# A change to a kernel

A Trainium2 kernel in Tile for eight cores. Each change is traced through the code before it is run; then its result is given, and at the end why.

## The inputs

From the reference program:

~~~python
kernel_name = 'mk_pixart_resid_d1_seqx_r4_7ef65d'
~~~

The reference program's inputs, by name, type and shape, before any split over the cores:

~~~text
x: bfloat16 [16, 128, 256]
ctx_1024: bfloat16 [16, 128, 256]
cond_1024: bfloat16 [16, 256]
L0_xcond_ln1_w: bfloat16 [256]
L0_xcond_ln1_b: bfloat16 [256]
L0_xcond_ln2_w: bfloat16 [256]
L0_xcond_ln2_b: bfloat16 [256]
L0_xcond_Wq: bfloat16 [1024, 256]
L0_xcond_Wkv: bfloat16 [2048, 256]
L0_xcond_Wo: bfloat16 [256, 1024]
L0_ffn_router_DE: bfloat16 [256, 8]
L0_ffn_w1_eDF: bfloat16 [8, 256, 704]
L0_ffn_w3_eDF: bfloat16 [8, 256, 704]
L0_ffn_w2_eFD: bfloat16 [8, 704, 256]
L0_ffn_ws1_DF: bfloat16 [256, 704]
L0_ffn_ws3_DF: bfloat16 [256, 704]
L0_ffn_ws2_FD: bfloat16 [704, 256]
~~~

## The kernel

This version passes the check below.

~~~python
import concourse.bass as bass
import concourse.tile as tile
from concourse import mybir
from concourse.libnrt import PhysicalAddress, get_dma_mask_from_physical, logical_to_physical_core_id
F32 = mybir.dt.float32
F16 = mybir.dt.float16
BF = mybir.dt.bfloat16
U32 = mybir.dt.uint32
I32 = mybir.dt.int32
ALU = mybir.AluOpType
ACT = mybir.ActivationFunctionType
AX = mybir.AxisListType
PSUM = bass.MemoryType.PSUM
ET = mybir.EngineType
B3 = ("core_a", "core_b", "hbm")
NF = 6
FT = 704 - 5 * 128
CAP = 64
def engines_to_root(arm, rank):
    core, root = (logical_to_physical_core_id(arm.logical - arm.logical % 8 + r, arm.node_id_4) for r in (rank, 0))
    return get_dma_mask_from_physical(core, root)
def nrow(c):
    return 128 if c < 5 else FT
def wchunk(w13, d, j, c):
    return w13[:, d, j * 768 + c * 128 : j * 768 + c * 128 + nrow(c)]
def input_shard_spec():
    return {
        "x": (B3, None, None),
        "ctx_1024": (B3, None, None),
        "cond_1024": (B3, None),
    }
def kernel(tc: tile.TileContext, ins: dict, outs: list) -> None:
    nc = tc.nc
    x, ctx, cond = ins["x"], ins["ctx_1024"], ins["cond_1024"]
    out = outs[0]
    with (
        tc.tile_pool(name="w", bufs=1) as wp,
        tc.tile_pool(name="sb", bufs=2) as sb,
        tc.tile_pool(name="s3", bufs=4) as s3,
        tc.tile_pool(name="pb", bufs=4, space=PSUM) as pb,
    ):
        xin = wp.tile([128, 2, 256], BF, name="xin")
        cin = wp.tile([128, 2, 256], BF, name="cin")
        cb = wp.tile([128, 392], BF, name="cb_s")
        cf = wp.tile([128, 136], F32, name="cf_s")
        ci = wp.tile([128, 8 * CAP], F16, name="ci_s")
        pvr = wp.tile([4, 256], BF, name="pvr")
        pvs = wp.tile([2, 256], BF, name="pvs")
        wqT = wp.tile([128, 2, 1024], BF, name="wqT")
        wkvT = wp.tile([128, 2, 2048], BF, name="wkvT")
        woT = wp.tile([128, 8, 256], BF, name="woT")
        rt = wp.tile([128, 2, 8], BF, name="rt")
        pieces = [slice(2, 5, 2), slice(8, 13, 2), slice(6, 15, 8), slice(3, 6, 2), slice(9, 14, 2), slice(7, 16, 8)]
        units = [list(range(16))[p] for p in pieces]
        ev = [wp.tile([128, len(u), 256], BF, name=f"ev{i}") for i, u in enumerate(units)]
        res = [wp.tile([128, 256], BF, name=f"res{b}") for b in range(2)]
        nc.sync.dma_start(out=xin[:], in_=x[:, :, :].rearrange("b p d -> p b d"))
        nc.sync.dma_start(out=cin[:], in_=ctx[:, :, :].rearrange("b p d -> p b d"))
        nc.gpsimd.dma_start(out=pvr[2:4, :], in_=cond[:, :])
        ln = [ins["L0_xcond_" + n][:].rearrange("(o d) -> o d", o=1) for n in ("ln2_w", "ln2_b", "ln1_w", "ln1_b")]
        nc.scalar.dma_start(out=pvr[1:2, :], in_=ln[1])
        nc.gpsimd.dma_start(out=pvr[0:1, :], in_=ln[0])
        diff = wp.tile([128, 128], F32, name="diff")
        nc.gpsimd.iota(diff[:], [[1, 128]], base=0, channel_multiplier=-1, allow_small_or_imprecise_dtypes=True)
        for i in range(2):
            nc.gpsimd.dma_start(out=pvs[i : i + 1, :], in_=ln[2 + i])
        wkv_d = ins["L0_xcond_Wkv"]
        wq_d = ins["L0_xcond_Wq"]
        for g in range(2):
            rows = slice(g * 512, g * 512 + 512)
            nc.sync.dma_start_transpose(out=wqT[:, :, rows], in_=wq_d[rows, :])
            nc.sync.dma_start_transpose(out=wkvT[:, :, rows], in_=wkv_d[rows, :])
        nc.sync.dma_start_transpose(out=wkvT[:, :, 1024:2048], in_=wkv_d[1024:2048, :])
        nc.sync.dma_start_transpose(out=woT[:], in_=ins["L0_xcond_Wo"][:, :])
        identb, ltb, onesb, e64 = cb[:, 0:128], cb[:, 128:256], cb[:, 256:384], cb[:, 384:392]
        identf, iota8 = cf[:, 0:128], cf[:, 128:136]
        vv = nc.vector
        wu = wp.tile([128, 128], BF, name="wu")
        vv.memset(wu[:], 0.0)
        vv.memset(onesb, 1.0)
        mhalf = wp.tile([128, 2], F32, name="mhalf")
        vv.memset(mhalf[:], -0.5)
        va = wp.tile([128, 4, 16, 65], BF, name="va")
        vv.memset(va[:, :, :, 64:65], 1.0)
        W13, W2 = {}, {}
        for e in [8, 0, 1, 2, 3, 4, 5, 6, 7]:
            w13 = wp.tile([128, 2, 1472], BF, name=f"w13_{e}")
            w2 = wp.tile([128, NF, 256], BF, name=f"w2_{e}")
            if e < 8:
                s1, s3_, s2 = ins["L0_ffn_w1_eDF"][e], ins["L0_ffn_w3_eDF"][e], ins["L0_ffn_w2_eFD"][e]
            else:
                s1, s3_, s2 = ins["L0_ffn_ws1_DF"][:, :], ins["L0_ffn_ws3_DF"][:, :], ins["L0_ffn_ws2_FD"][:, :]
            nc.sync.dma_start(out=w13[:, :, 0:704], in_=s1.rearrange("(t p) f -> p t f", p=128))
            nc.sync.dma_start(out=w13[:, :, 768:1472], in_=s3_.rearrange("(t p) f -> p t f", p=128))
            vv.memset(w2[FT:128, 5, :], 0.0)
            if e < 8:
                nc.sync.dma_start(out=w2[:, 0:5, :], in_=s2[0:640, :].rearrange("(t p) d -> p t d", p=128))
                nc.sync.dma_start(out=w2[0:FT, 5, :], in_=s2[640:704, :])
            W13[e], W2[e] = w13, w2
        hss = [wp.tile([128, NF, 128], BF, name=f"hss{b}") for b in range(2)]
        hTs = [wp.tile([128, NF, CAP], BF, name=f"hT{i}") for i in range(4)]
        for t in hss + hTs:
            vv.memset(t[FT:128, 5, :], 0.0)
        rtf = wp.tile([128, 2, 8], F32, name="rtf")
        lnf = wp.tile([128, 2, 4], F32, name="lnf")
        lnc = wp.tile([128, 2, 2], F32, name="lnc")
        lsc = wp.tile([128, 2, 2], F32, name="lsc")
        lbi = wp.tile([128, 2, 2], F32, name="lbi")
        kvT = [wp.tile([128, 2, 256], BF, name=f"kvT{b}") for b in range(2)]
        qT = [wp.tile([128, 8, 128], BF, name=f"qT{b}") for b in range(2)]
        kT = [wp.tile([128, 8, 256], BF, name=f"kT{b}") for b in range(2)]
        x2 = [wp.tile([128, 256], F32, name=f"x2_{b}") for b in range(2)]
        xn = [wp.tile([128, 256], BF, name=f"xn{b}") for b in range(2)]
        xnT = [wp.tile([128, 2, 128], BF, name=f"xnT{b}") for b in range(2)]
        mask = [wp.tile([128, 8], BF, name=f"mask{b}") for b in range(2)]
        Dg = [wp.tile([128, 8 * CAP], BF, name=f"Dg{b}") for b in range(2)]
        DT = [wp.tile([128, 4, 128], BF, name=f"DT{b}") for b in range(2)]
        on = [wp.tile([128, 16, 64], BF, name=f"on{b}") for b in range(2)]
        rcs = wp.tile([128, 32], F32, name="rcs")
        rtc = wp.tile([128, 2, 8], F32, name="rtc")
        vcopy, acopy = vv.tensor_copy, nc.scalar.copy
        wue = wp.tile([128, 1], BF, name="wue")
        def warm(n):
            for i in range(n):
                nc.tensor.matmul(pwu[:], wu[:], wu[:], start=True, stop=True)
        def transp(dst3, srcs, eng):
            p = pb.tile([128, 8, 128], BF, tag="pb", name="tp")
            for i, s in enumerate(srcs):
                nc.tensor.transpose(p[:, i, :], s, identb)
            eng(dst3, p[:, 0 : len(srcs), :])
        def ln_stat(b):
            sts = [s3.tile([128, 6], F32, name=f"st{j}") for j in range(2)]
            return sts, [lambda j=j: vv.bn_stats(sts[j][:], (cin, xin)[j][:, b, :]) for j in range(2)]
        def ln_rstd(sts):
            mv = s3.tile([128, 2, 2], F32, name="mv")
            t = s3.tile([128, 2], F32, name="rst")
            r = s3.tile([128, 2], F32, name="r")
            for j in (1, 0):
                vv.bn_aggr(mv[:, j, :], sts[j][:])
            for j, (mul, add) in ((1, (1.0 + 1e-5, 1e-10)), (0, (1.0, 1e-5))):
                vv.tensor_scalar(t[:, j : j + 1], mv[:, j, 1:2], mul, add, ALU.mult, ALU.add)
            nc.gpsimd.tensor_tensor(r[:], t[:], mhalf[:], ALU.pow)
            return mv, r
        def ln_first():
            mv = s3.tile([128, 2, 2], F32, name="mv")
            t = s3.tile([128, 2], F32, name="rst")
            r = s3.tile([128, 2], F32, name="r")
            for j, src in ((1, xin), (0, cin)):
                st = s3.tile([128, 6], F32, name=f"st{j}")
                vv.bn_stats(st[:], src[:, 0, :])
                vv.bn_aggr(mv[:, j, :], st[:])
                if j:
                    vv.tensor_scalar(t[:, 1:2], mv[:, 1, 1:2], 1.0 + 1e-5, 1e-10, ALU.mult, ALU.add)
                else:
                    vv.tensor_scalar(t[:, 0:1], mv[:, 0, 1:2], 1e-5, None, ALU.add)
                nc.gpsimd.tensor_tensor(r[:, j : j + 1], t[:, j : j + 1], mhalf[:, 0:1], ALU.pow)
            return mv, r
        def ln_norm(b, j, z):
            mv, r = z
            n = s3.tile([128, 256], BF, name="n")
            vv.tensor_scalar(n[:], (cin, xin)[j][:, b, :], mv[:, j, 0:1], r[:, j : j + 1], ALU.subtract, ALU.mult)
            return b, j, n
        def ln_T(z, engs="va"):
            b, j, n = z
            if engs == "vv":
                p = pb.tile([128, 2, 128], BF, tag="pb", name="tpk")
                ps_ = [p[:, d, :] for d in range(2)]
            else:
                ps_ = [pb.tile([128, 128], BF, tag="pb", name=f"tpk{d}")[:] for d in range(2)]
            for d in range(2):
                nc.tensor.transpose(ps_[d], n[:, d * 128 : d * 128 + 128], identb)
            for d in range(2):
                sc = lnc[:, d, 0:1] if j == 0 else lsc[:, b, d : d + 1]
                bi = lnc[:, d, 1:2] if j == 0 else lbi[:, b, d : d + 1]
                dst = kvT[b][:, d, j * 128 : j * 128 + 128]
                if engs[d] == "v":
                    vv.tensor_scalar(dst, ps_[d], sc, bi, ALU.mult, ALU.add)
                else:
                    nc.scalar.activation(dst, ps_[d], ACT.Identity, bias=bi, scale=sc)
        def proj_q(b, u, eng):
            p = pb.tile([128, 4, 128], F32, tag="pb", name="pq")
            for i in range(4):
                t = u * 4 + i
                for d in range(2):
                    nc.tensor.matmul(p[:, i, :], wqT[:, d, t * 128 : t * 128 + 128], kvT[b][:, d, 128:256], start=d == 0, stop=d == 1)
            eng(qT[b][:, u * 4 : u * 4 + 4, :], p[:])
        def proj_k(b, u, eng):
            p = pb.tile([128, 2, 256], F32, tag="pb", name="pk")
            for i in range(2):
                t = u * 2 + i
                for d in range(2):
                    nc.tensor.matmul(p[:, i, :], wkvT[:, d, t * 128 : t * 128 + 128], kvT[b][:, d, :], start=d == 0, stop=d == 1)
            eng(kT[b][:, u * 2 : u * 2 + 2, :], p[:])
        def proj_v(b, j, g, eng):
            p = pb.tile([128, 512], F32, tag="pb", name="pv_")
            for d in range(2):
                nc.tensor.matmul(p[:], kvT[b][:, d, j * 128 : j * 128 + 128], wkvT[:, d, 1024 + g * 512 : 1536 + g * 512], start=d == 0, stop=d == 1)
            eng(va[:, b * 2 + j, g * 8 : g * 8 + 8, 0:64], p[:].rearrange("p (h f) -> p h f", f=64))
        pa_cm = tc.tile_pool(name="pa", bufs=2, space=PSUM)
        pa = pa_cm.__enter__()
        pwu = pa.tile([128, 128], F32, tag="pa", name="pwu")
        PTs = {}
        def S(b, g):
            ps = pa.tile([128, 2, 2, 2, 128], F32, tag="pa", name="ps")
            for i in range(2):
                t = g * 2 + i
                for kt in range(2):
                    for par in range(2):
                        rows = slice(par * 64, par * 64 + 64)
                        nc.tensor.matmul(ps[:, par, i, kt, :], kT[b][rows, t, kt * 128 : kt * 128 + 128], qT[b][rows, t, :], start=True, stop=True)
            PT = s3.tile([128, 2, 2, 2, 128], BF, tag="PT", name="PT")
            nc.scalar.activation(PT[:], ps[:], ACT.Exp, scale=0.125)
            PTs[b, g] = PT
        def AV(b, *gs):
            pos_ = []
            for g in gs:
                PT = PTs.pop((b, g))
                po = pb.tile([128, 4, 65], F32, tag="pb", name="po")
                for h in range(4):
                    for kt in range(2):
                        nc.tensor.matmul(po[:, h, :], PT[:, h % 2, h // 2, kt, :], va[:, b * 2 + kt, g * 4 + h, :], start=kt == 0, stop=kt == 1)
                pos_.append(po)
            rc = [rcs[:, b * 16 + g * 4 : b * 16 + g * 4 + 4].unsqueeze(2) for g in gs]
            for r, po in zip(rc, pos_):
                vv.reciprocal(r, po[:, :, 64:65])
            for r, po, g in zip(rc, pos_, gs):
                vv.tensor_tensor(on[b][:, g * 4 : g * 4 + 4, :], po[:, :, 0:64], r.broadcast_to([128, 4, 64]), ALU.mult)
        ots = {}
        def on_T(b, half, eng=None):
            if half == 0:
                ots[b] = sb.tile([128, 8, 128], BF, tag="ot", name="ot")
            onf = on[b][:].rearrange("p h f -> p (h f)")
            transp(ots[b][:, half * 4 : half * 4 + 4, :], [onf[:, t * 128 : t * 128 + 128] for t in range(half * 4, half * 4 + 4)], eng or vcopy)
        mvs, rs, rhs_ = {}, {}, {}
        def postA(b):
            ot = ots[b]
            pw = pb.tile([128, 256], F32, tag="pb", name="pw")
            for t in range(8):
                nc.tensor.matmul(pw[:], ot[:, t, :], woT[:, t, :], start=t == 0, stop=t == 7)
            vv.tensor_tensor(x2[b][:], pw[:], xin[:, b, :], ALU.add)
        def postStat(b):
            st = s3.tile([128, 6], F32, name="st0")
            vv.bn_stats(st[:], x2[b][:])
            mv = s3.tile([128, 2], F32, name="mv2")
            vv.bn_aggr(mv[:], st[:])
            r = s3.tile([128, 2], F32, name="r")
            t = s3.tile([128, 1], F32, name="rst1")
            vv.tensor_scalar(t[:], mv[:, 1:2], 1e-5, None, ALU.add)
            nc.gpsimd.tensor_tensor(r[:, 0:1], t[:], mhalf[:, 0:1], ALU.pow)
            nc.gpsimd.tensor_scalar(r[:, 1:2], r[:, 0:1], 0.5, None, ALU.mult)
            mvs[b], rs[b] = mv, r
        def postN(b):
            vv.tensor_scalar(xn[b][:], x2[b][:], mvs[b][:, 0:1], rs[b][:, 0:1], ALU.subtract, ALU.mult)
        def postNT(b):
            p = (pb if b else pc_).tile([128, 2, 128], BF, tag="pb" if b else "h", name=f"tpn{b}")
            for d in range(2):
                nc.tensor.transpose(p[:, d, :], xn[b][:, d * 128 : d * 128 + 128], identb)
            nc.scalar.copy(xnT[b][:], p[:])
        xfTs = {}
        def postB(b):
            xfT = sb.tile([128, 2, 128], F32, tag="xfT", name="xfT")
            p = pc_.tile([128, 2, 128], F32, tag="h", name="tpf")
            for d in range(2):
                nc.tensor.transpose(p[:, d, :], x2[b][:, d * 128 : d * 128 + 128], identf)
            acopy(xfT[:], p[:])
            xfTs[b] = xfT
        m8s, ths = {}, {}
        def postC(b):
            xfT = xfTs[b]
            pr = pc_.tile([128, 8], F32, tag="h", name="pr")
            for d in range(2):
                nc.tensor.matmul(pr[:], xfT[:, d, :], rtc[:, d, :], start=d == 0, stop=d == 1)
            m8 = sb.tile([128, 8], F32, name="m8")
            vv.max(m8[:], pr[:])
            vv.tensor_scalar(mask[b][:], pr[:], m8[:, 0:1], None, ALU.is_equal)
            m8s[b] = m8
        def postG(b):
            th = sb.tile([128, 1], F32, name="th")
            nc.scalar.activation(th[:], m8s[b][:, 0:1], ACT.Tanh, scale=rs[b][:, 1:2])
            ths[b] = th
        def postD(b):
            pc = pb.tile([128, 8], F32, tag="pb", name="pc")
            nc.tensor.matmul(pc[:], onesb, e64, start=True, stop=False)
            if b == 1:
                nc.tensor.matmul(pc[:], onesb, mask[0][:], start=False, stop=False)
            nc.tensor.matmul(pc[:], ltb, mask[b][:], start=False, stop=True)
            gt = sb.tile([128, 1], F32, name="gt")
            vv.tensor_scalar(gt[:], ths[b][:], 0.5, 0.5, ALU.mult, ALU.add)
            junk = sb.tile([128, 8], F32, name="junk")
            slot = sb.tile([128, 1], F32, name="slot")
            vv.scalar_tensor_tensor(junk[:], pc[:], 1.0, mask[b][:], ALU.mult, ALU.mult, accum_out=slot[:])
            vv.tensor_scalar(Dg[b][:], ci[:], slot[:], gt[:], ALU.is_equal, ALU.mult)
        def postE(b):
            p = pc_.tile([128, 4, 128], BF, tag="h", name="tpd")
            for q in range(4):
                nc.tensor.transpose(p[:, q, :], Dg[b][:, q * 128 : q * 128 + 128], identb)
            vv.tensor_scalar(DT[b][:], p[:], 0.0, None, ALU.is_gt)
        def up(e, rhs, c0, k, n, dst, late=False):
            m = min(k, 5 - c0) * n
            p1 = pc_.tile([128, 512], F32, tag="h", name="p1")
            p3 = pc_.tile([128, 512], F32, tag="h", name="p3") if m else None
            for j, p in enumerate((p1, p3)):
                for c in range(c0, c0 + k):
                    if c < 5 or j == 0:
                        for d in range(2):
                            w = wchunk(W13[e], d, j, c) if c < 5 else W13[e][:, d, 640:768]
                            nc.tensor.matmul(p[:, (c - c0) * n : (c - c0 + 1) * n], w, rhs(d), start=d == 0, stop=d == 1)
            s = s3.tile([128, 512], BF, tag="s", name="s")
            def silu():
                nc.scalar.activation(s[:, 0 : k * n], p1[:, 0 : k * n], ACT.Silu)
            def mul():
                if m:
                    vv.tensor_tensor(dst[:, 0:m], s[:, 0:m], p3[:, 0:m], ALU.mult)
                if m < k * n:
                    vv.tensor_tensor(dst[0:FT, m : m + n], s[0:FT, m : m + n], p1[FT:128, m : m + n], ALU.mult)
            if late:
                return silu, mul
            silu()
            return mul
        def pair_tails(e):
            nc.gpsimd.tensor_copy(W13[e][:, :, 704:768], W13[e][:, :, 1408:1472])
        def h_shared(b, c0, k, late=False):
            return up(8, lambda d: xnT[b][:, d, :], c0, k, 128, hss[b][:, c0 : c0 + k, :].rearrange("p c t -> p (c t)"), late)
        started = set()
        HALF = slice(0, 128), slice(128, 256)
        def w2_shared(b, cs, col=slice(0, 256), stop=False):
            for c in cs:
                nc.tensor.matmul((acc[b] if b == 0 else acc1[col.start])[:], hss[b][:, c, :], W2[8][:, c, col], start=(b, col.start) not in started, stop=stop and c == cs[-1])
                started.add((b, col.start))
        hts, acc1 = {}, {}
        def h_exp(e):
            hts[e] = hTs[e % 4]
            return up(e, lambda d: xgT[d][:, e * CAP : e * CAP + CAP], 0, NF, CAP, hts[e][:].rearrange("p c t -> p (c t)"))
        ops = {}
        def w2_exp(e):
            q, i = e // 2, e % 2
            if i == 0:
                ops[q] = pb.tile([128, 2, 128], F32, tag="pb", name="oT")
            for d in range(2):
                for c in range(NF):
                    nc.tensor.matmul(ops[q][:, d, i * CAP : i * CAP + CAP], W2[e][:, c, d * 128 : d * 128 + 128], hts[e][:, c, :], start=c == 0, stop=c == NF - 1)
        def oT_copy(q, eng2=None):
            oTs = sb.tile([128, 2, 128], BF, tag="oTs", name="oTs")
            if eng2:
                vcopy(oTs[:, 0, :], ops[q][:, 0, :])
                eng2(oTs[:, 1, :], ops[q][:, 1, :])
            else:
                vcopy(oTs[:], ops[q][:])
            ops[q] = oTs
        def scat(q):
            oTs = ops[q]
            p = pb.tile([128, 2, 128], BF, tag="pb", name="otp")
            for d in range(2):
                nc.tensor.transpose(p[:, d, :], oTs[:, d, :], identb)
            o = s3.tile([128, 256], BF, tag="osc", name="o")
            vcopy(o[:], p[:].rearrange("p d t -> p (d t)"))
            ops[q] = o
        def scat2(q, b, col=slice(0, 256)):
            nc.tensor.matmul((acc[b] if b == 0 else acc1[col.start])[:], DT[b][:, q, :], ops[q][:, col], start=(b, col.start) not in started, stop=b == 0 and q == 3)
            started.add((b, col.start))
        with tc.manual_schedule(engines={ET.PE, ET.Activation, ET.DVE, ET.Pool}):
            nc.scalar.activation(wue[:], wu[:, 0:1], ACT.Exp)
            vv.tensor_scalar(identb, diff[:], 0.0, None, ALU.is_equal)
            z0 = ln_first()
            nc.gpsimd.dma_start(out=rt[:], in_=ins["L0_ffn_router_DE"][:, :].rearrange("(t p) e -> p t e", p=128))
            pvp = pa.tile([128, 2, 4], BF, tag="pa", name="pvp")
            warm(30)
            for d in range(2):
                nc.tensor.transpose(pvp[:, d, :], pvr[:, d * 128 : d * 128 + 128], identb[0:4, 0:4])
            acopy(lnf[:], pvp[:])
            def ln2(b):
                vv.scalar_tensor_tensor(lsc[:, b, :], lnf[:, :, 2 + b], 1.0, lnf[:, :, 0], ALU.add, ALU.mult)
                vv.scalar_tensor_tensor(lbi[:, b, :], lnf[:, :, 2 + b], 1.0, lnf[:, :, 1], ALU.add, ALU.mult)
                vv.tensor_add(lbi[:, b, :], lbi[:, b, :], lnf[:, :, 2 + b])
            nx0 = ln_norm(0, 1, z0)
            st1, stats1 = ln_stat(1)
            stats1[1]()
            ln2(0)
            nc0 = ln_norm(0, 0, z0)
            warm(5)
            ln_T(nx0)
            stats1[0]()
            warm(2)
            pvq = pa.tile([128, 2, 2], BF, tag="pa", name="pvq")
            for d in range(2):
                nc.tensor.transpose(pvq[:, d, :], pvs[:, d * 128 : d * 128 + 128], identb[0:2, 0:2])
            acopy(lnc[:], pvq[:])
            warm(2)
            ln_T(nc0)
            z1 = ln_rstd(st1)
            ln2(1)
            proj_q(0, 0, acopy)
            proj_k(0, 0, vcopy)
            ws2 = ins["L0_ffn_ws2_FD"]
            for c, t in enumerate(ev):
                nc.gpsimd.dma_start(out=W2[8][0 : nrow(c), c, :], in_=ws2[c * 128 : c * 128 + nrow(c), :])
                nc.gpsimd.memset(t[:], 0.0)
            nc.gpsimd.iota(ci[:], [[1, 8 * CAP]], base=0, channel_multiplier=0, allow_small_or_imprecise_dtypes=True)
            nc.gpsimd.tensor_scalar(ltb, diff[:], 0.0, None, ALU.is_gt)
            nc.gpsimd.tensor_scalar(identf, diff[:], 0.0, None, ALU.is_equal)
            nc.gpsimd.iota(iota8, [[1, 8]], base=0, channel_multiplier=0, allow_small_or_imprecise_dtypes=True)
            nc.gpsimd.tensor_scalar(e64, iota8, CAP / 128.0, None, ALU.mult)
            pair_tails(8)
            proj_k(0, 1, acopy)
            proj_q(0, 1, acopy)
            S(0, 0)
            S(0, 1)
            nx1 = ln_norm(1, 1, z1)
            nc1 = ln_norm(1, 0, z1)
            proj_k(0, 2, vcopy)
            ln_T(nx1, "vv")
            proj_k(0, 3, vcopy)
            ln_T(nc1, "vv")
            S(0, 2)
            proj_v(0, 0, 0, acopy)
            proj_v(0, 1, 0, vcopy)
            S(0, 3)
            proj_v(0, 0, 1, acopy)
            proj_v(0, 1, 1, vcopy)
            AV(0, 0, 1)
            proj_q(1, 0, acopy)
            proj_k(1, 0, vcopy)
            AV(0, 2)
            proj_k(1, 1, acopy)
            on_T(0, 0)
            AV(0, 3)
            proj_q(1, 1, acopy)
            prt = pb.tile([128, 8], F32, tag="pb", name="prt")
            for d in range(2):
                nc.tensor.matmul(prt[:], onesb, rt[:, d, :], start=d == 0, stop=d == 1)
            vcopy(rtf[:], rt[:])
            for d in range(2):
                vv.scalar_tensor_tensor(rtc[:, d, :], prt[:], -1.0 / 256, rtf[:, d, :], ALU.mult, ALU.add)
            S(1, 0)
            S(1, 1)
            proj_k(1, 2, vcopy)
            proj_k(1, 3, vcopy)
            on_T(0, 1)
            proj_v(1, 0, 0, acopy)
            S(1, 2)
            S(1, 3)
            pa_cm.__exit__(None, None, None)
            pc_cm = tc.tile_pool(name="pc", bufs=4, space=PSUM)
            pc_ = pc_cm.__enter__()
            postA(0)
            proj_v(1, 1, 0, vcopy)
            postStat(0)
            proj_v(1, 0, 1, acopy)
            proj_v(1, 1, 1, acopy)
            AV(1, 0, 1)
            postB(0)
            postN(0)
            AV(1, 2, 3)
            postC(0)
            postNT(0)
            on_T(1, 0, acopy)
            postG(0)
            nc.scalar.activation(wue[:], wu[:, 0:1], ACT.Silu)
            on_T(1, 1)
            xgT = [wp.tile([128, 8 * CAP], BF, name=f"xgT{d}") for d in range(2)]
            def gather(b):
                for d in range(2):
                    nc.tensor.matmul(pg[d][:], xn[b][:, d * 128 : d * 128 + 128], Dg[b][:], start=b == 0, stop=b == 1)
            m1 = h_shared(0, 0, 2)
            postD(0)
            postA(1)
            postStat(1)
            for e in range(8):
                pair_tails(e)
            m2 = h_shared(0, 2, 2)
            m1()
            postB(1)
            pg = [pb.tile([128, 512], F32, tag="pb", name=f"pg{d}") for d in range(2)]
            gather(0)
            m2()
            postN(1)
            postC(1)
            s3_, m3 = h_shared(0, 4, 2, late=True)
            postG(1)
            s3_()
            postNT(1)
            postD(1)
            m3()
            postE(0)
            acc = [pb.tile([128, 256], F32, tag="pb", name="acc0")]
            w2_shared(0, (0, 1))
            gather(1)
            s1_, m1 = h_shared(1, 0, 2, late=True)
            for c0, c1 in ((0, 128), (128, 512)):
                vcopy(xgT[0][:, c0:c1], pg[0][:, c0:c1])
                acopy(xgT[1][:, c0:c1], pg[1][:, c0:c1])
            s1_()
            m1()
            gd = sb.tile([128, 32], F32, name="gd")
            gcnt = sb.tile([128, 1], F32, name="gcnt")
            gj = sb.tile([128, 32], F32, name="gj")
            gcb = sb.tile([128, 1], BF, name="gcb")
            c9 = sb.tile([128, 9], F32, name="c9")
            tot = sb.tile([128, 1], F32, name="tot")
            n8 = sb.tile([128, 1], F32, name="n8")
            bad = wp.tile([128, 1], I32, name="bad")
            def guard1():
                vv.tensor_scalar(gd[:], rcs[:], 1e-25, None, ALU.is_ge)
                vv.scalar_tensor_tensor(gj[:], rcs[:], 1e25, gd[:], ALU.is_le, ALU.mult, accum_out=gcnt[:])
                vcopy(gcb[:], gcnt[:])
            def guard2():
                pk_ = pb.tile([128, 9], F32, tag="pb", name="pk_")
                for b in range(2):
                    nc.tensor.matmul(pk_[:, 0:8], onesb, mask[b][:], start=b == 0, stop=b == 1)
                nc.tensor.matmul(pk_[:, 8:9], onesb, gcb[:], start=True, stop=True)
                vcopy(c9[:], pk_[:])
            def guard3():
                vv.tensor_reduce(tot[:], c9[:], axis=AX.X, op=ALU.add)
                vv.tensor_scalar(c9[:, 0:8], c9[:, 0:8], float(CAP), None, ALU.is_le)
                vv.tensor_reduce(n8[:], c9[:, 0:8], axis=AX.X, op=ALU.add)
                vv.scalar_tensor_tensor(tot[:], n8[:], 65536.0, tot[:], ALU.mult, ALU.add)
                vv.tensor_scalar(bad[:], tot[:], 8 * 65536.0 + 4352.0, None, ALU.not_equal)
            for q in range(4):
                a, b = 2 * q, 2 * q + 1
                m = h_exp(a)
                if q > 1:
                    scat2(q - 2, 0)
                if q:
                    w2_exp(a - 1)
                m()
                if q:
                    oT_copy(q - 1)
                m = h_exp(b)
                if q == 0:
                    w2_shared(0, (2, 3))
                w2_exp(a)
                m()
                if q:
                    scat(q - 1)
                else:
                    guard1()
                if q == 1:
                    guard2()
                if q == 2:
                    guard3()
            w2_shared(0, (4, 5))
            bv = nc.values_load(bad[0:1, 0:1], min_val=0, max_val=1, skip_runtime_bounds_check_because="is_not_equal writes 0 or 1")
            w2_exp(7)
            oT_copy(3)
            scat2(2, 0)
            postE(1)
            m2 = h_shared(1, 4, 2)
            scat(3)
            m1 = h_shared(1, 2, 2)
            m2()
            scat2(3, 0)
            vv.tensor_tensor(res[0][:], acc[0][:], x2[0][:], ALU.add)
            m1()
        with tc.collective(replica_groups=[list(range(8))], shared_outs=[t[:] for t in ev], sems=len(ev)) as cc:
            def send(arm, b, col):
                rank = arm.logical % 8
                root = logical_to_physical_core_id(arm.logical - rank, arm.node_id_4)
                pa_ = PhysicalAddress.from_phys(root, node_id=arm.node_id_4)
                (i,) = [i for i, u in enumerate(units) if rank * 2 + b in u]
                cc.remote_dma(
                    ev[i][:, units[i].index(rank * 2 + b), col], res[b][:, col], remote_sem=cc.sems[i], pid=pa_.pnc, routing_id=pa_.rid,
                    dma_engine_mask=engines_to_root(arm, rank),
                )
            def sends():
                for arm in tc.SwitchCoreId([ET.Pool], n=128):
                    if arm.logical % 8:
                        send(arm, 0, slice(0, 256))
                        for col in HALF:
                            send(arm, 1, col)
            for arm in tc.SwitchCoreId([ET.Pool], n=128):
                if arm.logical % 8 == 0:
                    cc.wait_entry_barrier(synchronizes=[t[:] for t in ev])
                    for i, u in enumerate(units):
                        n = sum(bin(engines_to_root(arm, k // 2)).count("1") << k % 2 for k in u)
                        cc.wait_inc(cc.sems[i], n, acquire=[ev[i][:]])
            dst = out[:, :, :].rearrange("n p d -> p n d")
            for p, t in zip(pieces, ev):
                nc.sync.dma_start(out=dst[:, p, :], in_=t[:])
            with tc.If(bv, preferred_fallthrough_block=False) as cmp:
                fallback(tc, sb, s3, pc_, pb, xin, qT, kT, va, woT, rtf, iota8, identb, identf, mhalf, W13, W2, x2, xn, xnT, on, res)
                cc.rebase()
                sends()
            with cmp.Else():
                cc.rebase()
                with tc.manual_schedule(engines={ET.PE, ET.Activation, ET.DVE}):
                    for col in HALF:
                        acc1[col.start] = pc_.tile([128, 128], F32, tag="h", name="acc1")
                        for q in range(4):
                            scat2(q, 1, col)
                        w2_shared(1, (0, 1, 4, 5), col)
                    for col in HALF:
                        w2_shared(1, (2, 3), col, stop=True)
                        vv.tensor_tensor(res[1][:, col], acc1[col.start][:], x2[1][:, col], ALU.add)
                sends()
            pc_cm.__exit__(None, None, None)
        for b in range(2):
            nc.gpsimd.dma_start(out=dst[:, b, :], in_=res[b][:])
def fallback(tc, sb, s3, pc_, pb, xin, qT, kT, va, woT, rtf, iota8, identb, identf, mhalf, W13, W2, x2, xn, xnT, on, res):
    nc = tc.nc
    vv = nc.vector
    gm = [sb.tile([128, 8], F32, name=f"f_gm{b}") for b in range(2)]
    for b in range(2):
        for g in range(4):
            ps = [pc_.tile([128, 2, 256], F32, tag="h", name=f"f_ps{par}") for par in range(2)]
            for i in range(2):
                for par in range(2):
                    t = g * 2 + i
                    rows = slice(par * 64, par * 64 + 64)
                    nc.tensor.matmul(ps[par][:, i, :], qT[b][rows, t, :], kT[b][rows, t, :], start=True, stop=True)
            nm = sb.tile([128, 2, 2], F32, name="f_nm")
            for par in range(2):
                vv.tensor_reduce(nm[:, par, :], ps[par][:], axis=AX.X, op=ALU.max)
            nm2 = sb.tile([128, 2, 2], F32, name="f_nm2")
            vv.tensor_scalar(nm2[:], nm[:], -0.125, None, ALU.mult)
            P = s3.tile([128, 4, 256], BF, tag="PT", name="f_P")
            for i in range(2):
                for par in range(2):
                    nc.scalar.activation(P[:, i * 2 + par, :], ps[par][:, i, :], ACT.Exp, bias=nm2[:, par, i : i + 1], scale=0.125)
            pt = pb.tile([128, 8, 128], BF, tag="pb", name="f_pt")
            for h in range(4):
                for kt in range(2):
                    nc.tensor.transpose(pt[:, h * 2 + kt, :], P[:, h, kt * 128 : kt * 128 + 128], identb)
            PT = s3.tile([128, 8, 128], BF, tag="PT", name="f_PT")
            vv.tensor_copy(PT[:], pt[:])
            po = pb.tile([128, 4, 65], F32, tag="pb", name="f_po")
            for h in range(4):
                for kt in range(2):
                    nc.tensor.matmul(po[:, h, :], PT[:, h * 2 + kt, :], va[:, b * 2 + kt, g * 4 + h, :], start=kt == 0, stop=kt == 1)
            rc = sb.tile([128, 4, 1], F32, name="f_rc")
            vv.reciprocal(rc[:], po[:, :, 64:65])
            vv.tensor_tensor(on[b][:, g * 4 : g * 4 + 4, :], po[:, :, 0:64], rc[:].broadcast_to([128, 4, 64]), ALU.mult)
        onf = on[b][:].rearrange("p h f -> p (h f)")
        p = pb.tile([128, 8, 128], BF, tag="pb", name="f_tp")
        for t in range(8):
            nc.tensor.transpose(p[:, t, :], onf[:, t * 128 : t * 128 + 128], identb)
        ot = sb.tile([128, 8, 128], BF, tag="ot", name="f_ot")
        vv.tensor_copy(ot[:], p[:])
        pw = pb.tile([128, 256], F32, tag="pb", name="f_pw")
        for t in range(8):
            nc.tensor.matmul(pw[:], ot[:, t, :], woT[:, t, :], start=t == 0, stop=t == 7)
        vv.tensor_tensor(x2[b][:], pw[:], xin[:, b, :], ALU.add)
        st = sb.tile([128, 6], F32, name="f_st")
        vv.bn_stats(st[:], x2[b][:])
        mv = sb.tile([128, 2], F32, name="f_mv")
        vv.bn_aggr(mv[:], st[:])
        t_ = sb.tile([128, 1], F32, name="f_t")
        r = sb.tile([128, 1], F32, name="f_r")
        vv.tensor_scalar(t_[:], mv[:, 1:2], 1e-5, None, ALU.add)
        nc.gpsimd.tensor_tensor(r[:], t_[:], mhalf[:, 0:1], ALU.pow)
        xf = sb.tile([128, 256], F32, tag="xf", name="f_xf")
        vv.tensor_scalar(xf[:], x2[b][:], mv[:, 0:1], r[:], ALU.subtract, ALU.mult)
        vv.tensor_copy(xn[b][:], xf[:])
        p = pb.tile([128, 2, 128], F32, tag="pb", name="f_tpf")
        for d in range(2):
            nc.tensor.transpose(p[:, d, :], xf[:, d * 128 : d * 128 + 128], identf)
        xfT = sb.tile([128, 2, 128], F32, tag="xfT", name="f_xfT")
        vv.tensor_copy(xfT[:], p[:])
        vv.tensor_copy(xnT[b][:], p[:])
        pr = pb.tile([128, 8], F32, tag="pb", name="f_pr")
        for d in range(2):
            nc.tensor.matmul(pr[:], xfT[:, d, :], rtf[:, d, :], start=d == 0, stop=d == 1)
        m8 = sb.tile([128, 8], F32, name="f_m8")
        vv.max(m8[:], pr[:])
        ix = sb.tile([128, 8], U32, name="f_ix")
        vv.max_index(ix[:], m8[:], pr[:])
        ixf = sb.tile([128, 1], F32, name="f_ixf")
        vv.tensor_copy(ixf[:], ix[:, 0:1])
        th = sb.tile([128, 1], F32, name="f_th")
        nc.scalar.activation(th[:], m8[:, 0:1], ACT.Tanh, scale=0.5)
        gt = sb.tile([128, 1], F32, name="f_gt")
        vv.tensor_scalar(gt[:], th[:], 0.5, 0.5, ALU.mult, ALU.add)
        vv.tensor_scalar(gm[b][:], iota8, ixf[:], gt[:], ALU.is_equal, ALU.mult)
    for e in [8] + list(range(8)):
        for b in range(2):
            if e == 8:
                xg = xnT[b]
            else:
                g_ = sb.tile([128, 256], BF, tag="o", name="f_g")
                vv.tensor_scalar(g_[:], xn[b][:], gm[b][:, e : e + 1], None, ALU.mult)
                p = pb.tile([128, 2, 128], BF, tag="pb", name="f_tpg")
                for d in range(2):
                    nc.tensor.transpose(p[:, d, :], g_[:, d * 128 : d * 128 + 128], identb)
                xg = sb.tile([128, 2, 128], BF, tag="oTs", name="f_xg")
                vv.tensor_copy(xg[:], p[:])
            hT = sb.tile([128, NF, 128], BF, tag="hTs", name="f_hT")
            for c0, k in ((0, 4), (4, 2)):
                ph = [pc_.tile([128, 512], F32, tag="h", name=f"f_ph{j}") for j in range(2)]
                s = s3.tile([128, 512], BF, tag="s", name="f_s")
                for c in range(c0, c0 + k):
                    n, cs = nrow(c), slice((c - c0) * 128, (c - c0 + 1) * 128)
                    for j in range(2):
                        for d in range(2):
                            nc.tensor.matmul(ph[j][0:n, cs], wchunk(W13[e], d, j, c), xg[:, d, :], start=d == 0, stop=d == 1)
                    nc.scalar.activation(s[0:n, cs], ph[0][0:n, cs], ACT.Silu)
                    vv.tensor_tensor(hT[0:n, c, :], s[0:n, cs], ph[1][0:n, cs], ALU.mult)
            pf = pb.tile([128, 256], F32, tag="pb", name="f_pf")
            for c in range(NF):
                nc.tensor.matmul(pf[:], hT[0 : nrow(c), c, :], W2[e][0 : nrow(c), c, :], start=c == 0, stop=c == NF - 1)
            vv.tensor_add(x2[b][:], x2[b][:], pf[:])
    for b in range(2):
        vv.tensor_copy(res[b][:], x2[b][:])
~~~

## The check

Each version is built for the chip and then run in the instruction-level simulator with its race detector on. The run must end, and the outputs must be finite and agree with the reference within bounds. A version can fail by a data race, a semaphore race, a deadlock, NaN or inf, wrong values, a read of memory that it has not written, or a refusal by the build. The simulator fills memory that was never written with NaN and refuses most reads of bytes that still belong to an earlier tile. Tile gives a tile its slot at its first write; tiles of one tag take their slots in the order in which the code first writes them, while other ready work may be reordered; a deadlock over slots is found when the kernel is built.

## Change 1, to the kernel above

~~~diff
--- before.py
+++ after.py
@@ -12,13 +12,15 @@
 AX = mybir.AxisListType
 PSUM = bass.MemoryType.PSUM
 ET = mybir.EngineType
-B3 = ("core_a", "core_b", "hbm")
+B3 = ("core_b", "core_a", "hbm")
 NF = 6
 FT = 704 - 5 * 128
 CAP = 64
 def engines_to_root(arm, rank):
     core, root = (logical_to_physical_core_id(arm.logical - arm.logical % 8 + r, arm.node_id_4) for r in (rank, 0))
     return get_dma_mask_from_physical(core, root)
+def shard(rank):
+    return 4 * (rank >> 1 & 1) + 2 * (rank >> 2) + (rank & 1)
 def nrow(c):
     return 128 if c < 5 else FT
 def wchunk(w13, d, j, c):
@@ -50,7 +52,7 @@
         wkvT = wp.tile([128, 2, 2048], BF, name="wkvT")
         woT = wp.tile([128, 8, 256], BF, name="woT")
         rt = wp.tile([128, 2, 8], BF, name="rt")
-        pieces = [slice(2, 5, 2), slice(8, 13, 2), slice(6, 15, 8), slice(3, 6, 2), slice(9, 14, 2), slice(7, 16, 8)]
+        pieces = [slice(2, 10, 2), slice(10, 16, 2), slice(3, 11, 2), slice(11, 16, 2)]
         units = [list(range(16))[p] for p in pieces]
         ev = [wp.tile([128, len(u), 256], BF, name=f"ev{i}") for i, u in enumerate(units)]
         res = [wp.tile([128, 256], BF, name=f"res{b}") for b in range(2)]
@@ -556,9 +558,10 @@
                 rank = arm.logical % 8
                 root = logical_to_physical_core_id(arm.logical - rank, arm.node_id_4)
                 pa_ = PhysicalAddress.from_phys(root, node_id=arm.node_id_4)
-                (i,) = [i for i, u in enumerate(units) if rank * 2 + b in u]
+                n = shard(rank) * 2 + b
+                (i,) = [i for i, u in enumerate(units) if n in u]
                 cc.remote_dma(
-                    ev[i][:, units[i].index(rank * 2 + b), col], res[b][:, col], remote_sem=cc.sems[i], pid=pa_.pnc, routing_id=pa_.rid,
+                    ev[i][:, units[i].index(n), col], res[b][:, col], remote_sem=cc.sems[i], pid=pa_.pnc, routing_id=pa_.rid,
                     dma_engine_mask=engines_to_root(arm, rank),
                 )
             def sends():
@@ -571,7 +574,7 @@
                 if arm.logical % 8 == 0:
                     cc.wait_entry_barrier(synchronizes=[t[:] for t in ev])
                     for i, u in enumerate(units):
-                        n = sum(bin(engines_to_root(arm, k // 2)).count("1") << k % 2 for k in u)
+                        n = sum(bin(engines_to_root(arm, r)).count("1") << b for r in range(1, 8) for b in range(2) if shard(r) * 2 + b in u)
                         cc.wait_inc(cc.sems[i], n, acquire=[ev[i][:]])
             dst = out[:, :, :].rearrange("n p d -> p n d")
             for p, t in zip(pieces, ev):
~~~

### Trace

1. The diff, hunk by hunk.
   - `B3` changes from `("core_a", "core_b", "hbm")` to `("core_b", "core_a", "hbm")`: the major two axes of the split of `x`, `ctx_1024` and `cond_1024` are swapped.
   - New `shard(rank)`: host-side integer arithmetic.
   - `pieces` goes from six slices to four. `units`, the list `ev` (tiles `ev0`..`ev3`), the `sems=len(ev)` count and every loop over `ev` follow.
   - `send`: the output index is `n = shard(rank) * 2 + b` instead of `rank * 2 + b`.
   - The root's wait count is summed over `r` and `b` with a `shard(r) * 2 + b in u` filter.

2. Does `shard` match the new axis order? In the passing code rank r held shard r under order (a, b, h), so with three axes of size two a = r>>2, b = r>>1 & 1, h = r & 1. With b major the index is 4b + 2a + h, and `4 * (rank >> 1 & 1) + 2 * (rank >> 2) + (rank & 1)` is that, since `>>` binds tighter than `&`. Values for r = 0..7: 0, 1, 4, 5, 2, 3, 6, 7. This is a permutation, and rank 0 keeps shard 0, so the root's own `dst[:, b, :]` for b = 0, 1 remains right.

3. Do the pieces cover the output? `slice(2, 10, 2)` gives 2, 4, 6, 8; `slice(10, 16, 2)` gives 10, 12, 14; `slice(3, 11, 2)` gives 3, 5, 7, 9; `slice(11, 16, 2)` gives 11, 13, 15. Together that is 2..15, each once. The `ev` shapes are [128, 4, 256], [128, 3, 256], [128, 4, 256], [128, 3, 256]. The total is still 14 rows of 512 B per partition, so no SBUF growth arises. `dst[:, p, :]` has the same shapes, so the four output DMAs are well formed.

4. Do sends and waits agree? Sender r = 1: n = 2 lands in `ev0` index 0, and n = 3 in `ev2` index 0. Sender r = 4: shard 2, n = 4 and 5, giving `ev0` index 1 and `ev2` index 1. Sender r = 2: shard 4, n = 8 and 9, giving index 3 in each. Sender r = 7: n = 14 and 15, giving index 2 of `ev1` and of `ev3`.
   Each b = 0 block is one DMA and each b = 1 block is two (the `HALF` loop). The wait for `ev0` sums the masks' bit counts of r = 1, 2, 4, 5, shifted by 0. The wait for `ev2` sums the same ranks shifted by 1, two DMAs each. `ev1` and `ev3` take r = 3, 6, 7. The per-engine increments match as they did when `k // 2` was the rank and `k % 2` the block. The generator's inner `b` and `r` do not leak, and `n` in the outer scope is read only after the sum. The counts balance.

5. Are the evacuation tiles still prepared? `nc.gpsimd.memset(t[:], 0.0)` runs for each of the four `t`, and `shared_outs=[t[:] for t in ev]` and `synchronizes` list the same four. This closes for `ev` itself.

6. The same loop does something else, and its trip count is the length of `ev`:
   `for c, t in enumerate(ev):`
   `nc.gpsimd.dma_start(out=W2[8][0 : nrow(c), c, :], in_=ws2[c * 128 : c * 128 + nrow(c), :])`
   Before the change there were six trips, c = 0..5, equal to `NF`: five of 128 rows and the last of `FT` = 64 rows, 704 rows in all. Now the trips are c = 0 (rows 0..127), c = 1 (128..255), c = 2 (256..383) and c = 3 (384..511). Rows 512..703 of `ws2` are never loaded.

7. Does another line write `W2[8]` chunks 4 and 5? In the setup loop, `if e < 8:` guards both `w2` DMAs, so e = 8 is skipped there. The only other write is `vv.memset(w2[FT:128, 5, :], 0.0)`, which covers partitions 64..127 of chunk 5. Left unwritten are chunk 4 on all 128 partitions and chunk 5 on partitions 0..63. `pair_tails(8)` touches `W13[8]`, not `W2[8]`. Nothing else names `W2[8]` as an output.

8. Who reads those bytes? `w2_shared(0, (4, 5))`, after the q loop, issues
   `nc.tensor.matmul(... hss[b][:, c, :], W2[8][:, c, col], ...)`
   with c = 4 and col = 0..255 as moving operand. It is unconditional and runs before `values_load`, so every core takes it. The earlier calls `w2_shared(0, (0, 1))` and `w2_shared(0, (2, 3))` read only loaded chunks. In the `Else` branch `w2_shared(1, (0, 1, 4, 5), col)` would read them again, and `fallback` reads `W2[e][0 : nrow(c), c, :]` for c = 4, 5 too.

9. Could those bytes hold another tile's finite data? `w2_8` comes from pool `wp` with `bufs=1` and its own name, opened first, and none of its tiles is released in the printed code. The bytes are therefore never written. They carry the simulator's NaN fill.

10. Would an order or build fault come earlier? Two fewer Pool DMAs and two fewer memsets remove work but no wait that another buffer relies on: the removed DMAs wrote only `W2[8]` chunks 4 and 5. PSUM tags `pb`, `pa` and `h` are untouched, so slot order is unchanged. Four semaphores instead of six is a smaller request. Whether the spec reader accepts the swapped tuple is not in the printed lines, but the same three axis names are used.

11. Weighing. The sharding and collective rewrite is consistent. The fault is the hidden coupling of the shared expert's W2 load to `len(ev)`. It is certain on every schedule and on every core, and it is met first at the c = 4 matmul of `w2_shared(0, (4, 5))`, a read of never-written SBUF. NaN in the output would be only its consequence. The forecast is failure by a read of unwritten memory.

Verdict before the run: it reads memory that it has not written, or goes out of bounds (chance of passing: 2 in 100).

### Result

The version read memory that it had not written, or went out of bounds.

~~~text
concourse.bass_interp.WorkerFailure: Worker process crashed during simulation: 1 (exit code 1), 2 (exit code 1), 3 (exit code 1), 4 (exit code 1), 5 (exit code 1), 6 (exit code 1), 7 (exit code 1), 8 (exit code 1)
Worker 1 raised RuntimeError: Attempt to read data for sbuf tensor w2_8_146 (id: 28) accessed memory that's uninitialized
(The other workers' errors are in this exception's `raised`, and on stderr.)
~~~

## Trying a fix

Steps 6 to 9 found this fault: `w2_8_146` is `W2[8]`, its load loop `for c, t in enumerate(ev):` cut to four trips. Workers 1 to 8 report it. The repair must load all `NF` chunks and clear only the `ev` tiles that exist.

~~~diff
--- before.py
+++ after.py
@@ -395,7 +395,8 @@
             proj_k(0, 0, vcopy)
             ws2 = ins["L0_ffn_ws2_FD"]
-            for c, t in enumerate(ev):
+            for c in range(NF):
                 nc.gpsimd.dma_start(out=W2[8][0 : nrow(c), c, :], in_=ws2[c * 128 : c * 128 + nrow(c), :])
-                nc.gpsimd.memset(t[:], 0.0)
+                if c < len(ev):
+                    nc.gpsimd.memset(ev[c][:], 0.0)
             nc.gpsimd.iota(ci[:], [[1, 8 * CAP]], base=0, channel_multiplier=0, allow_small_or_imprecise_dtypes=True)
             nc.gpsimd.tensor_scalar(ltb, diff[:], 0.0, None, ALU.is_gt)
~~~

`range(NF)` loads chunks 0 to 5, so rows 0 to 703 of `ws2` arrive and the existing memset fills the rest of chunk 5. The guard still clears `ev0` to `ev3` once each. No tile or semaphore is added. The remaining risk is a fault in the collective rewrite that the early stop hid: the swapped axes, the output order or the four wait totals. Their recount balances, so a pass is likely. Chance of passing: 92 in 100.

The patched version passed the check.

The run confirms that six loads of `W2[8]` suffice, with the shard order, pieces and wait totals of the change kept; the patched version was not run on a chip. The patch cures the fault and gives up nothing. Two separate loops, over `NF` and over `ev`, would serve as well. "Workers 1 to 8 report it" says more than the message shows: eight workers crashed, but only worker 1's error is printed.

## Why change 1 failed

The deciding rule comes from the check: a version can fail by a read of memory that it has not written, such as a matmul's moving operand. Before the change these lines were protected only because `ev` happened to have as many tiles as `NF` counts chunks. The message does not name the instruction, so the c = 4 matmul is only the likely reader.

A chip would be harmed: those matmuls would multiply by whatever SBUF held, and every core's output would be wrong (not run).

The trace in hindsight. The forecast was right. Steps 6 to 8 decided it, and they hold. The recounted figures hold: 14 rows, shards 0, 1, 4, 5, 2, 3, 6, 7, and 704 weight rows. The patched version keeps the new `shard`, `B3`, `pieces` and wait sums, which settles step 10's doubt about the swapped tuple, for the build and the simulator.

To carry over. When a change alters the length of a list, look at every loop over that list for a second job indexed by the same counter, and recount that job's trips against the constant it really needs, here `NF`.
